# A change to a kernel

A Trainium2 kernel in raw Bass for eight cores. Each change is traced through the code before it is run; then its result is given, and at the end why.

## The reference

~~~python
import numpy as np
import jax
import jax.numpy as jnp
def _softmax(x, axis=-1):
    return jax.nn.softmax(x, axis=axis)
def _gelu(x):
    return jax.nn.gelu(x, approximate=True)
def _silu(x):
    return jax.nn.silu(x)
def _sigmoid(x):
    return jax.nn.sigmoid(x)
def _layernorm(x, axis=-1, eps=1e-5):
    m = jnp.mean(x, axis=axis, keepdims=True)
    v = jnp.var(x, axis=axis, keepdims=True)
    return (x - m) / jnp.sqrt(v + eps)
def _scatter_add(tgt, idx, src, axis=0):
    return tgt.at[idx].add(src)
def _segment_sum(src, seg, n):
    return jax.ops.segment_sum(src, seg, n)
kernel_name = 'mk_prb_d1_jaxref_1024_58c630'
def setup_inputs(seed: int = 0):
    np.random.seed(seed)
    _w = jnp.asarray
    def _L0_attn_setup():
        import math
        import jax, jax.numpy as jnp
        import numpy as np
        N_HEADS = 16
        D_EMBED = 1024
        key = jax.random.key(seed)
        ks = jax.random.split(key, 5)
        b, l, d = (2, 2048, D_EMBED)
        return {'x': jax.random.normal(ks[0], (b, l, d), dtype=jnp.float32), 'w_in': jax.random.normal(ks[1], (3 * d, d), dtype=jnp.float32) * 0.02, 'b_in': jax.random.normal(ks[2], (3 * d,), dtype=jnp.float32) * 0.02, 'w_out': jax.random.normal(ks[3], (d, d), dtype=jnp.float32) * 0.02, 'b_out': jax.random.normal(ks[4], (d,), dtype=jnp.float32) * 0.02}
    _L0_attn_in = _L0_attn_setup()
    def _L0_ffn_setup():
        import jax, jax.numpy as jnp
        import numpy as np
        TOP_K = 2
        key = jax.random.key(seed)
        ks = jax.random.split(key, 6)
        B, T, H, E, F = (2, 2048, 1024, 8, 4096)
        s = 0.02
        return {'hidden_states': jax.random.normal(ks[0], (B, T, H), dtype=jnp.float32), 'router_w': jax.random.normal(ks[1], (E, H), dtype=jnp.float32) * s, 'w1': jax.random.normal(ks[2], (E, F, H), dtype=jnp.float32) * s, 'b1': jax.random.normal(ks[3], (E, F), dtype=jnp.float32) * s, 'w2': jax.random.normal(ks[4], (E, H, F), dtype=jnp.float32) * s, 'b2': jax.random.normal(ks[5], (E, H), dtype=jnp.float32) * s}
    _L0_ffn_in = _L0_ffn_setup()
    _d = {
        "L0_attn_x": _L0_attn_in["x"],
        "L0_attn_w_in": _L0_attn_in["w_in"],
        "L0_attn_b_in": _L0_attn_in["b_in"],
        "L0_attn_w_out": _L0_attn_in["w_out"],
        "L0_attn_b_out": _L0_attn_in["b_out"],
        "L0_ffn_router_w": _L0_ffn_in["router_w"],
        "L0_ffn_w1": _L0_ffn_in["w1"],
        "L0_ffn_b1": _L0_ffn_in["b1"],
        "L0_ffn_w2": _L0_ffn_in["w2"],
        "L0_ffn_b2": _L0_ffn_in["b2"],
    }
    _x0 = _d["L0_attn_x"]
    _d["L0_attn_x"] = jax.random.normal(jax.random.fold_in(jax.random.key(seed), 1), (8, 2048, 1024), dtype=_x0.dtype)
    del _x0
    return _d
def reference(L0_attn_x, L0_attn_w_in, L0_attn_b_in, L0_attn_w_out, L0_attn_b_out, L0_ffn_router_w, L0_ffn_w1, L0_ffn_b1, L0_ffn_w2, L0_ffn_b2):
    def _L0_attn_ref(x, w_in, b_in, w_out, b_out):
        import math
        import jax, jax.numpy as jnp
        import numpy as np
        N_HEADS = 16
        D_EMBED = 1024
        b, l, d = x.shape
        h = N_HEADS
        scale = 1.0 / math.sqrt(d // h)
        x_proj = (x @ w_in.T + b_in).reshape(b, l, h, -1)
        q, k, v = jnp.split(x_proj, 3, axis=-1)
        att = jnp.einsum('blhd,bmhd->blmh', q, k) * scale
        att = jax.nn.softmax(att, axis=2)
        opt = jnp.einsum('blmh,blhd->blhd', att, v).reshape(b, l, d)
        return opt @ w_out.T + b_out
    def _L0_ffn_ref(hidden_states, router_w, w1, b1, w2, b2):
        import jax, jax.numpy as jnp
        import numpy as np
        TOP_K = 2
        x = hidden_states
        router_logits = jnp.einsum('bth,eh->bte', x, router_w)
        topk_values, topk_indices = jax.lax.top_k(router_logits, TOP_K)
        topk_weights = jax.nn.softmax(topk_values.astype(jnp.float32), axis=-1).astype(x.dtype)
        h1 = jnp.einsum('bth,efh->btef', x, w1) + b1
        h1 = jax.nn.gelu(h1, approximate=False)
        expert_outputs = jnp.einsum('btef,ehf->bteh', h1, w2) + b2
        gather_idx = topk_indices[..., None]
        topk_expert_outputs = jnp.take_along_axis(expert_outputs, gather_idx, axis=2)
        mixed_output = jnp.sum(topk_expert_outputs * topk_weights[..., None], axis=2)
        return mixed_output
    x = L0_attn_x
    xn = _layernorm(x, axis=-1)
    x = x + _L0_attn_ref(xn, L0_attn_w_in, L0_attn_b_in, L0_attn_w_out, L0_attn_b_out) + _L0_ffn_ref(xn, L0_ffn_router_w, L0_ffn_w1, L0_ffn_b1, L0_ffn_w2, L0_ffn_b2)
    return x
~~~

## The kernel

This version passes the check below. Parts that the changes do not touch are left out, as marked.

~~~python
import numpy as np
import concourse.bass as bass
import concourse.bacc as bacc
import concourse.mybir as mybir
from concourse.bass_utils import run_bass_kernel_spmd
F32 = mybir.dt.float32
BF16 = mybir.dt.bfloat16
I32 = mybir.dt.int32
AF = mybir.ActivationFunctionType
ALU = mybir.AluOpType
AX = mybir.AxisListType.X
ds = bass.ds
T = 2048
D = 1024
NH = 16
E = 8
F = 4096
ND = 8
NC = 32
NTT = 16
NS = 2 * T
NW = 16
CAP = 456
TAIL = CAP - 256
NXT = NW * 2 + NW * TAIL // 128
NT = 32
NB = 7
HB = NB * 128
HC = HB + NS + CAP
EPS = 1e-5
NOROW = 1 << 20
GROUPS = [list(range(6, 19)), list(range(19, 32)), list(range(0, 6)) + list(range(32, 39))]
PIECES = [(6, 13), (13, 19), (19, 26), (26, 32), (0, 6), (32, 39)]
STORE_ORDER = [4, 0, 1, 2, 3, 5]
def visit_rounds():
    def threes(head):
        starts = list(range(head, NC, 3))
        return ([list(range(head))] if head else []) + [list(range(i, min(i + 3, NC))) for i in starts]
    todo = [threes(1), threes(2), threes(0)]
    return [(g, todo[g][i]) for i in range(len(todo[0])) for g in ((0, 2, 1) if i == len(todo[2]) - 1 else (0, 1, 2))
            if i < len(todo[g])]
ROUNDS = visit_rounds()
def tile_order():
    order, ready, k = [], [], 0
    for g in range(NW):
        order += [2 * g, 2 * g + 1]
        while k < NXT - 2 * NW and k * 128 < (g + 1) * TAIL:
            order.append(2 * NW + k)
            k += 1
        ready.append(len(order))
    return order, ready
XORDER, XREADY = tile_order()
def placed_by(q):
    if q == 5:
        return NW
    return min(NW, E + (PIECES[q][1] * 128 - 1) // (CAP // 2 + 1))
def pieces_from(w):
    return [q for q, (a, b) in enumerate(PIECES[:5]) if w * CAP <= a * 128 < (w + 1) * CAP]
WPOS = [8196 + g * CAP * 4 for g in range(13)] + [2724 + g * CAP * 4 for g in range(3)]
HST1 = 0
HW0 = 31908
LN_ACT = (0, 2, 3, 5, 6, 8, 9, 11, 13)
def tiles_of_x(g):
    if g >= 13:
        return []
    a, b = WPOS[g] - 16384, WPOS[g] + CAP * 4 - 16384
    return [t for t in range(NTT) if a < (t + 1) * 1024 and t * 1024 < b]
def tile_parts(i):
    if i < 2 * NW:
        return [(i // 2, i % 2 * 128, 0, 128)]
    r0, parts = (i - 2 * NW) * 128, []
    for g in range(r0 // TAIL, (r0 + 127) // TAIL + 1):
        a, b = max(r0, g * TAIL), min(r0 + 128, (g + 1) * TAIL)
        parts.append((g, 256 + a - g * TAIL, a - r0, b - a))
    return parts
def gather_plan():
    plan, n = [], 0
    for tt in range(NTT):
        while n < NXT:
            g = max(w for w, _, _, _ in tile_parts(XORDER[n]))
            if g >= 13 or any(t > tt - 3 for t in tiles_of_x(g)) or n + 1 > 4 * (tt + 1):
                break
            n += 1
        plan.append(n)
    return plan
SORTED_BY = gather_plan()
LN_DVE = tuple(tt for tt in range(NTT) if tt not in LN_ACT)
WITHIN = "VectorE clamps every value of the table to this range"
def windows_at(n):
    first = SORTED_BY[-1]
    return [w for w in range(NW) if min(max(XREADY[w] + 1, first + w), NXT + 1) == n]
def cst_parts():
    e = np.arange(E, dtype=np.float32)
# ... lines 94 to 96 left out
    def rep(a):
        return np.broadcast_to(np.asarray(a, np.float32).reshape(1, -1), (128, np.size(a)))
    parts = [
        ("e8", rep(np.tile(8.0 - e, NTT))),
# ... lines 101 to 104 left out
        ("t32", rep(t * 128)),
        ("s32", t[None, :] * 128 + p[:, None]),
        ("p7", np.repeat(p[:, None], 7, axis=1)),
        ("b7", rep(np.arange(1, 8))),
        ("i128", rep(p)),
        ("tt32", rep(np.tile(np.arange(NTT), 2))),
        ("p1", p[:, None] + 1.0),
        ("tok", np.arange(NTT, dtype=np.float32)[None, :] * 128 + p[:, None]),
    ]
    return parts
CST = cst_parts()
NCST = sum(a.shape[1] for _, a in CST)
def build_nc():
    nc = bacc.Bacc("TRN2", target_bir_lowering=False)
    nc.disable_value_cache = True
    def dram_in(name, shape):
        return nc.dram_tensor(name, shape, F32, kind="ExternalInput").ap()
    d_x = dram_in("x", [T, D])
    d_wv = dram_in("wvr", [128, 8192])
    d_wo = dram_in("wor", [128, 8192])
    d_bvc = dram_in("bvc", [128, ND])
    d_b2b = dram_in("b2b", [E + 1, D])
    d_rout = dram_in("rout", [128, ND * E])
    d_w1 = dram_in("w1r", [NC, 128, 8192])
    d_b1c = dram_in("b1c", [128, E * NC])
    d_w2 = dram_in("w2r", [NC, 128, 8192])
    d_tri = dram_in("tri", [128, 384])
    d_cst = dram_in("cst", [128, NCST])
    d_out = nc.dram_tensor("out", [T, D], F32, kind="ExternalOutput").ap()
    d_xn = nc.dram_tensor("xn", [T, D], BF16, kind="Internal").ap()
    d_base = nc.dram_tensor("base", [T, D], F32, kind="Internal").ap()
    d_z = nc.dram_tensor("z", [T, D], F32, kind="Internal").ap()
    d_of = nc.dram_tensor("of", [NS, 4], I32, kind="Internal").ap()
    d_h = [nc.dram_tensor(f"h{q}", [128, NC, (b - a) * 128], BF16, kind="Internal").ap()
           for q, (a, b) in enumerate(PIECES)]
    A = nc.alloc_sbuf_tensor
    big = A("big", [128, 32768], F32).ap()
    ring = A("ring", [128, 32768], BF16).ap()
    hr = A("hr", [128, HC], BF16).ap()
    tri = A("tris", [128, 384], BF16).ap()
    b1w = A("b1w", [128, NC * NW], F32).ap()
    mask = A("mask", [128, 39], F32).ap()
    pay = A("pay", [128, 32 * 4], I32).ap()
    row_of = A("row_of", [128, NT * 4], I32).ap()
    zero = A("zero", [128, 1], F32).ap()
    slots = A("slots", [128, 4 * NTT], I32).ap()
    rows = A("rows", [128, NXT], I32).ap()
    tabs = A("tabs", [128, 4 * NW + NT + 3 * NB], I32).ap()
    tb_pe, tb_n = tabs[:, 0:NW], tabs[:, NW:2 * NW]
    tb_h, tb_b1 = tabs[:, 2 * NW:3 * NW], tabs[:, 3 * NW:4 * NW]
    tb_e2 = tabs[:, 4 * NW:4 * NW + NT]
    tb_hb = tabs[:, 4 * NW + NT:4 * NW + NT + NB]
    tb_yb = tabs[:, 4 * NW + NT + NB:4 * NW + NT + 2 * NB]
    tb_wb = tabs[:, 4 * NW + NT + 2 * NB:]
    xnT = big[:, 0:8192].bitcast(BF16)
    xnr = big[:, 8192:16384].bitcast(BF16)
    def x_tile(tt):
        return big[:, 16384 + tt * 1024:16384 + (tt + 1) * 1024]
    XW = ND * CAP
    xw = [big[:, a:a + XW // 2].bitcast(BF16) for a in WPOS]
    def xw_part(g, at, n):
        return xw[g].rearrange("p (c t) -> p c t", c=ND)[:, :, at:at + n]
    hst = [hr, big[:, HST1:HST1 + HC // 2].bitcast(BF16)]
    hw = [big[:, HW0 + i * CAP // 2:HW0 + (i + 1) * CAP // 2].bitcast(BF16) for i in range(3)]
    wvm = ring[:, 16384:24576]
    wo = ring[:, 24576:32768]
    stage = [ring[:, 24576 + i * 1024:24576 + (i + 1) * 1024] for i in range(8)]
    tmp = ring[:, 8192:16384].bitcast(F32)
    used = [0]
    def temp(n):
        used[0] += n
        return tmp[:, used[0] - n:used[0]]
    cst_all = temp(NCST)
    cst, at = {}, 0
    for name, a in CST:
        cst[name] = cst_all[:, at:at + a.shape[1]]
        at += a.shape[1]
    b1c = hr[:, 3584:3584 + 2 * E * NC].bitcast(F32)
# ... lines 183 to 207 left out
    lof, hif, rwf = temp(32), temp(32), temp(NXT)
    assert used[0] <= 4096, used[0]
    iden, ltri, ones = tri[:, 0:128], tri[:, 128:256], tri[:, 256:384]
    rout = hr[:, 384:448]
# ... lines 212 to 217 left out
    PSB = [nc.alloc_psum_tensor(f"P{i}", [128, 1024], F32).ap() for i in range(4)]
    bank = [PSB[i // 2][:, (i % 2) * 512:(i % 2 + 1) * 512] for i in range(8)]
    tb16 = [bank[i].bitcast(BF16) for i in range(4)]
    LGP, TRP, RWP = bank[2], bank[3], bank[2]
# ... lines 222 to 265 left out
    v_y = sem("v_y")
    v_out = sem("v_out")
    a_zero = sem("a_zero")
    a_sd = sem("a_sd")
    a_xn = sem("a_xn")
# ... lines 271 to 281 left out
            bank_of[n] = b
            bank_free[n] = last.get(b)
            last[b] = n + 1
    visits = []
    for r, (g, ks) in enumerate(ROUNDS):
        for i, v in enumerate(GROUPS[g]):
            visits.append((v, ks, 2 * r + (0 if i < PIECES[2 * g][1] - PIECES[2 * g][0] else 1)))
    last_visit = {}
    seen, first_visit, final_visit = set(), set(), {}
    for m, (v, ks, n) in enumerate(visits):
        for k in ks:
            last_visit[k] = m + 1
        if v not in seen:
            first_visit.add(m)
        seen.add(v)
        final_visit[v] = m + 1
    piece_end = {}
    for m, (v, ks, n) in enumerate(visits):
        piece_end[n] = m + 1
    NV = len(visits)
    TILES_FREE = [[i for i in range(9, 31) if (min((i + 1) * 1024, HW0) - 8196 - 1) // (CAP * 4) == w]
                  for w in range(NW)]
    TILES_LATE = [6, 7, 8, 31]
    FIRST = [i for w in range(NW) for i in TILES_FREE[w]] + TILES_LATE + list(range(6))
    assert sorted(FIRST) == list(range(NT))
    FINAL = sorted(range(NT), key=lambda i: max(final_visit[i], final_visit[38]))
    def h_stored(c, q):
        return dma_h[c % 2][q], 16 * (c // 2 + 1)
    with nc.Block() as blk:
        @blk.tensor
        def _(t):
            def logits(tt):
                if tt in LN_ACT:
                    t.wait_ge(a_xT, LN_ACT.index(tt) + 1)
                else:
                    t.wait_ge(v_xT, LN_DVE.index(tt) + 1)
                for d in range(ND):
                    mm = t.matmul(LGP[:, tt * 8:tt * 8 + 8], xnT[:, d * T + tt * 128:d * T + tt * 128 + 128],
                                  rout[:, d * E:(d + 1) * E], start=(d == 0), stop=(d == ND - 1))
                mm.then_inc(pe_log, 1)
            t.wait_ge(dma_const, 16 * 4)
            for tt in range(NTT):
                t.wait_ge(a_xn, tt + 1)
                for d in range(ND):
                    mm = t.transpose(tbx[tt % 4][:, d * 128:(d + 1) * 128],
                                     xnr[:, tt * D + d * 128:tt * D + (d + 1) * 128], iden)
                mm.then_inc(pe_tr, 1)
                if tt >= 3:
                    logits(tt - 3)
            for tt in range(NTT - 3, NTT):
# ... lines 332 to 335 left out
            def row_numbers():
                t.wait_ge(v_lo, 1)
                for j in range(32):
                    mm = t.matmul(RWP[:, 0:2 * NXT], oh_lo[:, j * 128:(j + 1) * 128],
                                  tok_hi[:, j * 2 * NXT:(j + 1) * 2 * NXT], start=(j == 0), stop=(j == 31))
                mm.then_inc(pe_rows, 1)
            t.wait_ge(dma_wo, 64)
            for ic in range(ND + 1):
                pr = PSB[2 + ic % 2]
                if ic < ND and ic % 2 == 0:
                    t.wait_ge(dma_wv[ic // 2], 16)
                if ic == 6:
# ... lines 348 to 367 left out
            def sorted_x(n, i):
                t.wait_ge(dma_rb[n % 8], 16 * (n // 8 + 1))
                if n == 0:
                    t.wait_ge(v_wT, 2)
                if n >= 4 and n % 2 == 0:
                    t.wait_ge(v_xw, n // 2 - 1)
                if n >= 4 and n % 2 == 1:
                    t.wait_ge(a_xw, n // 2 - 1)
                for d in range(ND):
                    mm = t.transpose(tb16[n % 4][:, d * 128:(d + 1) * 128],
                                     stage[n % 8][:, d * 128:(d + 1) * 128], iden)
                mm.then_inc(pe_xt, 1)
            er, sr = [], []
            PE = [mybir.EngineType.PE]
            def load_registers():
                t.wait_ge(v_tab, 1)
                _, regs = nc.values_load_multi_w_load_instructions(
                    tb_pe[0:1, :], engines=PE, min_val=0, max_val=7 * 1024, skip_runtime_bounds_check_because=WITHIN)
                er.extend(regs)
                _, nn = nc.values_load_multi_w_load_instructions(
                    tb_n[0:1, :], engines=PE, min_val=1, max_val=CAP, skip_runtime_bounds_check_because=WITHIN)
                for w in range(NW):
                    s_w = t.shape_register(w)
                    t.move_shape([s_w], [[(1, nn[w])]])
                    sr.append(s_w)
            sorted_tiles = 0
            for tt in range(NTT):
# ... lines 395 to 401 left out
                for d in range(ND):
                    for j in range(2):
                        t.matmul(pr[:, j * 512:(j + 1) * 512],
                                 xnT[:, d * T + tt * 128:d * T + tt * 128 + 128],
                                 wvm[:, d * 1024 + j * 512:d * 1024 + j * 512 + 512],
                                 start=(d == 0), stop=False)
                if tt == 0:
                    t.wait_ge(v_wT, 2)
                    t.wait_ge(a_mg, 9)
                for j in range(2):
                    mm = t.matmul(pr[:, j * 512:(j + 1) * 512], wTe[0:10, tt * 128:(tt + 1) * 128],
                                  b2e[0:10, j * 512:(j + 1) * 512], start=False, stop=True)
                mm.then_inc(pe_at, 1)
                if tt == 6:
# ... lines 416 to 420 left out
            def weights(c, w):
                if w == 0:
                    r = t.alloc_register(f"chunk{c}")
                    t.reg_mov(r, (c % 4) * 8192)
                    chunk_base[c] = t.snap(r, min_val=0, max_val=3 * 8192)
                aps = [ring[:, ds(er[w] + chunk_base[c] + d * 128, 128)] for d in range(ND)]
                for a in aps:
                    t.lower_ap(a, for_matmul_weights=True)
                return aps
            def window(c, w, wt):
                n = c * NW + w
                if w == 0:
                    t.wait_ge(dma_ring[c % 4], 64 * (c // 4 + 1))
                if c == 0:
                    t.wait_ge(v_xw, (XREADY[w] + 1) // 2)
                    t.wait_ge(a_xw, XREADY[w] // 2)
                if bank_free[n] is not None:
                    t.wait_ge(a_h, bank_free[n])
                elif c == 0:
# ... lines 440 to 445 left out
                mm.then_inc(pe_h, 1)
            nc.disable_value_cache = False
            wt = weights(0, 0)
            for n in range(sorted_tiles, NXT + 2):
# ... lines 450 to 455 left out
            for n in range(NW, NC * NW):
                ahead = weights((n + 1) // NW, (n + 1) % NW) if n + 1 < NC * NW else None
                window(n // NW, n % NW, wt)
                wt = ahead
# ... lines 460 to 462 left out
            t.wait_ge(a_h, NC * NW)
            for m, (v, ks, n) in enumerate(visits):
                if m == 0 or visits[m - 1][2] != n:
                    t.wait_ge(dma_hp[n % 2], 16 * (n // 2 + 1))
# ... lines 467 to 471 left out
                pr = PSB[m % 4]
                q = [i for i, (a, b) in enumerate(PIECES) if a <= v < b][0]
                nt = PIECES[q][1] - PIECES[q][0]
                for ki, k in enumerate(ks):
                    h0 = ki * nt * 128 + (v - first) * 128
                    for j in range(2):
                        w0 = (k % 4) * 8192 + j * 512
                        if v < NT:
                            rhs = ring[:, ds(e2[v] + w0, 512)]
                        else:
                            rhs = ring[:, w0 + (v - NT + 1) * 1024:w0 + (v - NT + 1) * 1024 + 512]
                        mm = t.matmul(pr[:, j * 512:(j + 1) * 512], hp[n % 2][:, h0:h0 + 128], rhs,
                                      start=(ki == 0), stop=(ki == len(ks) - 1))
                mm.then_inc(pe_y, 1)
        @blk.scalar
        def _(s):
            def evict_xT(tt):
                s.wait_ge(pe_tr, tt + 1)
                s.activation(xnT.rearrange("p (c t) -> p c t", c=ND)[:, :, tt * 128:(tt + 1) * 128],
                             tbx[tt % 4].rearrange("p (c t) -> p c t", c=ND), AF.Identity).then_inc(a_xT, 1)
            def deviation(g):
                s.wait_ge(v_mv, g + 1)
                s.activation(sd[:, 2 * g:2 * g + 2], mv.rearrange("p (t k) -> p t k", k=2)[:, 2 * g:2 * g + 2, 1],
                             AF.Sqrt, bias=epsc).then_inc(a_sd, 1)
            s.wait_ge(v_step, 1)
            deviation(0)
            for tt in range(NTT + 2):
                if tt < NTT:
                    if tt % 2 == 0 and tt < NTT - 2:
                        deviation(tt // 2 + 1)
                    s.wait_ge(v_nb, tt // 2 + 1)
# ... lines 503 to 524 left out
            def evict_xw(n, i):
                s.wait_ge(pe_xt, n + 1)
                parts = tile_parts(i)
                for g, _, _, _ in parts:
                    if g >= 13 and "xT" not in freed:
                        s.wait_ge(pe_at, NTT)
                        freed.append("xT")
# ... lines 532 to 539 left out
            def gelu(c, w):
                n = c * NW + w
                s.wait_ge(pe_h, n + 1)
                if n == 0:
                    s.wait_ge(dma_base[NTT - 1], 16)
                if n >= 3:
                    s.wait_ge(v_hc, n - 2)
                s.activation(hw[n % 3], bank[bank_of[n]][:, 0:CAP], AF.Gelu,
                             bias=b1w[:, c * NW + w:c * NW + w + 1]).then_inc(a_h, 1)
            for i in range(2):
                s.wait_ge(dma_xn[i], 16 * ND)
            for n in range(NXT + 2):
                if n < NXT and n % 2 == 1:
                    evict_xw(n, XORDER[n])
                for w in windows_at(n):
                    gelu(0, w)
            def clear(i):
                s.activation(big[:, i * 1024:(i + 1) * 1024], zero.to_broadcast([128, 1024]),
                             AF.Identity).then_inc(a_zero, 1)
            for n in range(NW, NC * NW):
                gelu(n // NW, n % NW)
                if n >= (NC - 1) * NW:
                    for i in TILES_FREE[n % NW]:
                        clear(i)
            s.wait_ge(v_hc, NC * NW)
            for i in TILES_LATE:
                clear(i)
            for q in range(6):
# ... lines 568 to 571 left out
        def _(v):
            steps = [0]
            def step(ins):
                steps[0] += 1
                ins.then_inc(v_step, 1)
                v.wait_ge(v_step, steps[0])
            def c3(ap, k):
                return ap.rearrange("p (t k) -> p t k", k=k)
            def bc(ap, n, k):
                return ap.unsqueeze(2).to_broadcast([128, n, k])
            def bcm(ap, n, k):
                return ap.unsqueeze(1).to_broadcast([128, n, k])
            v.memset(cum[0], 0.0)
            v.memset(cum[1], 0.0)
# ... lines 586 to 590 left out
            def stats(g):
                for tt in (2 * g, 2 * g + 1):
                    xt = x_tile(tt)
                    v.wait_ge(dma_x[tt], 16)
                    v.bn_stats(bnst[:, tt * 12:tt * 12 + 6], xt[:, 0:512])
                    step(v.bn_stats(bnst[:, tt * 12 + 6:tt * 12 + 12], xt[:, 512:1024]))
                    ins = v.bn_aggr(mv[:, 2 * tt:2 * tt + 2], bnst[:, tt * 12:tt * 12 + 12])
                ins.then_inc(v_mv, 1)
            def scales(g):
                v.wait_ge(a_sd, g + 1)
                step(v.reciprocal(rstd[:, 2 * g:2 * g + 2], sd[:, 2 * g:2 * g + 2]))
                v.scalar_tensor_tensor(nb[:, 2 * g:2 * g + 2], c3(mv, 2)[:, 2 * g:2 * g + 2, 0], -1.0,
                                       rstd[:, 2 * g:2 * g + 2], ALU.mult, ALU.mult).then_inc(v_nb, 1)
            def evict_xT(tt):
                v.wait_ge(pe_tr, tt + 1)
                v.tensor_copy(xnT.rearrange("p (c t) -> p c t", c=ND)[:, :, tt * 128:(tt + 1) * 128],
                              tbx[tt % 4].rearrange("p (c t) -> p c t", c=ND)).then_inc(v_xT, 1)
# ... lines 608 to 616 left out
            v.wait_ge(pe_log, NTT)
            e8 = cst["e8"]
            step(v.tensor_copy(lg, LGP[:, 0:128]))
            step(v.reduce_max(m1, c3(lg, 8), axis=AX))
# ... lines 621 to 633 left out
            step(v.tensor_copy(cum[0][:, 64:192], TRP[:, 128:256]))
            for i, k in enumerate((1, 2, 4, 8)):
                a, b = cum[i % 2], cum[(i + 1) % 2]
                step(v.tensor_add(b[:, 64:192], a[:, 64:192], a[:, 64 - 8 * k:192 - 8 * k]))
            incl = cum[0]
            cnt = incl[:, 184:192]
            v.tensor_add(rk, TRP[:, 0:128], incl[:, 56:184])
            step(v.tensor_tensor(c3(kc, 9), bc(cnt, 8, 9), bcm(cst["k9"], 8, 9), ALU.is_gt))
            step(v.reduce_sum(kf, c3(kc, 9), axis=AX))
            step(v.tensor_scalar_max(kr, kf, 1.0))
# ... lines 644 to 648 left out
            step(v.tensor_copy(ofc[0][:, 25:32], kf[:, 0:7]))
            for i, k in enumerate((1, 2, 4)):
                a, b = c3(ofc[i % 2], 16), c3(ofc[(i + 1) % 2], 16)
                step(v.tensor_add(b[:, :, 8:16], a[:, :, 8:16], a[:, :, 8 - k:16 - k]))
# ... lines 653 to 664 left out
            rs, cs, gs, vs = (sf8[:, i * 32:(i + 1) * 32] for i in range(4))
            v.tensor_copy(slots[:, 32:64], cs)
            step(v.tensor_tensor(c3(cw, 8), bcm(cst["m8"], 32, 8), bc(vs, 32, 8), ALU.mult))
            step(v.tensor_tensor(c3(cw, 8), c3(cw, 8), bc(rs, 32, 8), ALU.is_le))
            step(v.reduce_sum(ci, c3(cw, 8), axis=AX))
            v.tensor_add(gs, gs, ci)
            step(v.tensor_mul(vs, vs, ci))
            step(v.tensor_sub(pf, rs, vs))
            v.tensor_scalar(cs, gs, float(TAIL - 256), float(NW * 256 - 256), ALU.mult, ALU.add)
            step(v.scalar_tensor_tensor(rs, gs, 256.0, pf, ALU.mult, ALU.add))
            step(v.scalar_tensor_tensor(cs, pf, 256.0, cs, ALU.is_ge, ALU.mult))
            ps = slots[:, 0:32]
            step(v.tensor_add(ps, rs, cs))
            v.tensor_scalar(hi7, ps, 7, 0, ALU.arith_shift_right, ALU.arith_shift_right)
            step(v.tensor_scalar(lo7, ps, 127, 0, ALU.bitwise_and, ALU.bitwise_or))
            v.tensor_copy(hif, hi7)
            step(v.tensor_copy(lof, lo7))
            i128 = cst["i128"]
            step(v.tensor_tensor(c3(oh_hi, NXT), bcm(i128[:, 0:NXT], 32, NXT), bc(hif, 32, NXT), ALU.is_equal))
            v.wait_ge(dma_xn[0], 16 * ND)
            v.tensor_tensor(c3(oh_lo, 128), bcm(i128, 32, 128), bc(lof, 32, 128), ALU.is_equal)
            v.tensor_scalar_mul(c3(tok_hi, 2 * NXT)[:, :, 0:NXT], c3(oh_hi, NXT), cst["p1"])
            v.tensor_tensor(c3(tok_hi, 2 * NXT)[:, :, NXT:2 * NXT], c3(oh_hi, NXT), bc(cst["tt32"], 32, NXT),
                            ALU.mult).then_inc(v_lo, 1)
            pf4 = pay.bitcast(F32)
            ids = c3(pay, 4)
            wt1, wt2 = c3(pf4, 4)[:, 0:NTT, 2], c3(pf4, 4)[:, NTT:2 * NTT, 2]
            v.memset(ids[:, :, 0:2], NOROW)
            step(v.memset(ids[:, :, 2:4], 0))
            v.tensor_copy(ids[:, 0:NTT, 0], cst["tok"])
            v.tensor_copy(ids[:, NTT:2 * NTT, 1], cst["tok"])
            v.tensor_scalar(hi7, slots[:, 32:64], 7, 0, ALU.arith_shift_right, ALU.arith_shift_right)
            step(v.tensor_scalar(lo7, slots[:, 32:64], 127, 0, ALU.bitwise_and, ALU.bitwise_or))
            v.scalar_tensor_tensor(slots[:, 32:64], lo7, float(NT), hi7, ALU.mult, ALU.add)
            v.wait_ge(a_exp, 1)
            step(v.tensor_scalar_add(den, ex, 1.0))
            step(v.reciprocal(wt1, den))
            step(v.tensor_mul(wt2, ex, wt1))
            v.tensor_tensor(c3(wmf, 8), c3(oh1, 8), bc(wt1, NTT, 8), ALU.mult)
            step(v.tensor_tensor(c3(eq, 8), c3(oh2, 8), bc(wt2, NTT, 8), ALU.mult))
            v.tensor_add(c3(wm, 10)[:, :, 1:9], c3(wmf, 8), c3(eq, 8)).then_inc(v_wm, 1)
            v.wait_ge(pe_rows, 1)
            step(v.tensor_scalar(rwf, RWP[:, NXT:2 * NXT], 128.0, -1.0, ALU.mult, ALU.add))
            step(v.tensor_add(rwf, rwf, RWP[:, 0:NXT]))
            step(v.tensor_scalar(cw[:, 0:NXT], rwf, 0.0, float(NOROW), ALU.is_lt, ALU.mult))
            v.tensor_add(rows, rwf, cw[:, 0:NXT]).then_inc(v_rows, 1)
            v.wait_ge(v_rows, 1)
            step(v.tensor_tensor(c3(cw[:, 0:NW * 7], 7), bcm(wb[:, 1:8], NW, 7), bc(cst["wn"], NW, 7), ALU.is_le))
            step(v.reduce_sum(ew, c3(cw[:, 0:NW * 7], 7), axis=AX))
            v.tensor_add(endc, cnt, off)
            step(v.tensor_mul(ac, wb, we8))
            step(v.tensor_sub(ac, off, ac))
            step(v.tensor_tensor(c3(ohw, 8), bcm(cst["e0"], NW, 8), bc(ew, NW, 8), ALU.is_equal))
            step(v.tensor_tensor(c3(sel, 8), c3(ohw, 8), bcm(ac, NW, 8), ALU.mult))
            step(v.reduce_sum(sf, c3(sel, 8), axis=AX))
# ... lines 720 to 722 left out
            step(v.reduce_sum(wf, c3(sel, 8), axis=AX))
            step(v.tensor_mul(cw[:, 0:NW], cst["wn"], wf))
            step(v.tensor_add(sf, sf, cw[:, 0:NW]))
            step(v.tensor_sub(nf, nf, sf))
            step(v.tensor_tensor(nf, nf, wf, ALU.min))
            v.tensor_scalar(tb_n, nf, 1.0, float(CAP), ALU.max, ALU.min)
            v.tensor_scalar(tb_h, sf, float(NS), float(HB), ALU.min, ALU.add)
            v.tensor_scalar_mul(tb_pe, ew, 1024.0)
            v.tensor_scalar_mul(tb_b1, ew, float(NC))
            step(v.tensor_tensor(c3(cw[:, 0:NT * 7], 7), bcm(off[:, 1:8], NT, 7), bc(cst["t32"], NT, 7), ALU.is_le))
            step(v.reduce_sum(et, c3(cw[:, 0:NT * 7], 7), axis=AX))
            v.tensor_scalar_mul(tb_e2, et, 1024.0)
            step(v.tensor_tensor(c3(cw[:, 0:NT * 7], 7), bcm(off[:, 1:8], NT, 7), bc(cst["s32"], NT, 7), ALU.is_le))
            step(v.reduce_sum(es, c3(cw[:, 0:NT * 7], 7), axis=AX))
            v.tensor_tensor(mask[:, 0:NT], es, et, ALU.is_equal)
# ... lines 738 to 744 left out
            step(v.scalar_tensor_tensor(gt, tbf, 128.0, off[:, 1:8], ALU.mult, ALU.is_lt))
            step(v.scalar_tensor_tensor(es[:, 0:7], tbf, 128.0, cst["p7"], ALU.mult, ALU.add))
            step(v.tensor_tensor(c3(cw[:, 0:49], 7), bcm(off[:, 1:8], 7, 7), bc(es[:, 0:7], 7, 7), ALU.is_le))
            step(v.reduce_sum(et[:, 0:7], c3(cw[:, 0:49], 7), axis=AX))
            step(v.tensor_tensor(et[:, 0:7], et[:, 0:7], cst["b7"], ALU.is_equal))
            v.tensor_mul(mask[:, NT:39], et[:, 0:7], gt).then_inc(v_tab, 1)
            v.wait_ge(pe_wt, 1)
# ... lines 752 to 754 left out
            DVE = [mybir.EngineType.DVE]
            _, hb = nc.values_load_multi_w_load_instructions(
                tb_hb[0:1, :], engines=DVE, min_val=HB, max_val=HB + NS - 128, skip_runtime_bounds_check_because=WITHIN)
            _, hc = nc.values_load_multi_w_load_instructions(
                tb_h[0:1, :], engines=DVE, min_val=HB, max_val=HB + NS, skip_runtime_bounds_check_because=WITHIN)
            freed = []
            def evict_xw(n, i):
# ... lines 762 to 783 left out
            def place_h(c, w):
                n = c * NW + w
                if c >= 2:
                    for q in pieces_from(w):
                        v.wait_ge(*h_stored(c - 2, q))
                v.wait_ge(a_h, n + 1)
                if n >= 1:
                    v.wait_ge(v_hc, n)
                v.tensor_copy(hst[c % 2][:, ds(hc[w], CAP)], hw[n % 3]).then_inc(v_hc, 1)
            def copy_bounds(c):
                v.wait_ge(v_hc, (c + 1) * NW)
                if c >= 2:
                    v.wait_ge(*h_stored(c - 2, 5))
                for b in range(NB):
                    v.tensor_copy(hst[c % 2][:, b * 128:(b + 1) * 128],
                                  hst[c % 2][:, ds(hb[b], 128)]).then_inc(v_bc, 1)
            for n in range(SORTED_BY[-1], NXT + 4):
                if n < NXT and n % 2 == 0:
                    evict_xw(n, XORDER[n])
                for w in windows_at(n - 2):
                    place_h(0, w)
            copy_bounds(0)
            def weigh_masks():
                _, wb = nc.values_load_multi_w_load_instructions(
                    tb_wb[0:1, :], engines=DVE, min_val=2, max_val=(NT - 1) * 4 + 2,
                    skip_runtime_bounds_check_because=WITHIN)
                wrow = row_of.bitcast(F32)
                v.wait_ge(dma_of, 16)
                v.tensor_mul(mask[:, 0:NT], mask[:, 0:NT], c3(wrow, 4)[:, :, 2])
                for b in range(NB):
                    v.tensor_mul(mask[:, NT + b:NT + b + 1], mask[:, NT + b:NT + b + 1], wrow[:, ds(wb[b], 1)])
# ... lines 815 to 823 left out
            prev = {}
            for m, (vi, ks, n) in enumerate(visits):
                v.wait_ge(pe_y, m + 1)
                if m in first_visit and vi == GROUPS[2][0]:
                    for q in range(6):
                        v.wait_ge(*h_stored(NC - 1, q))
                mk = mask[:, vi:vi + 1]
                if vi >= NT:
                    yt = big[:, ds(yb[vi - NT], 1024)]
                    v.wait_ge(v_y, m)
                    v.scalar_tensor_tensor(yt, PSB[m % 4], mk, yt, ALU.mult, ALU.add).then_inc(v_y, 1)
                    bound = m + 1
                    continue
                yt = big[:, vi * 1024:(vi + 1) * 1024]
                if m in first_visit:
                    v.wait_ge(dma_y0[vi], 16)
                else:
                    v.wait_ge(v_y, max(prev[vi], bound))
                v.scalar_tensor_tensor(yt, PSB[m % 4], mk, yt, ALU.mult, ALU.add).then_inc(v_y, 1)
                prev[vi] = m + 1
            for j, i in enumerate(FINAL):
                v.wait_ge(dma_zg[j % NTT], 16 * (j // NTT + 1))
                yt = big[:, i * 1024:(i + 1) * 1024]
                v.tensor_add(yt, yt, ring[:, j % NTT * 2048:(j % NTT + 1) * 2048].bitcast(F32)).then_inc(v_out, 1)
        @blk.gpsimd
        def _(g):
            g.dma_start(tri, d_tri).then_inc(dma_const, 16)
            g.dma_start(rout, d_rout).then_inc(dma_const, 16)
            g.dma_start(bvc, d_bvc).then_inc(dma_const, 16)
            g.dma_start(b2e[1:10, :], d_b2b).then_inc(dma_const, 16)
            g.dma_start(cst_all, d_cst).then_inc(dma_cst, 16)
            g.dma_start(b1c, d_b1c).then_inc(dma_cst, 16)
            def row4(ap):
                return ap.rearrange("p (a n) -> p a n", a=4)
            def load_chunk(r, quarters=range(4)):
                src = d_w1[r] if r < NC else d_w2[r - NC]
                for i in quarters:
                    if r >= 4 and r < 36:
                        g.wait_ge(pe_h, min((r - 3) * NW + 4 * i, NC * NW))
                        if r >= NC and i == 1:
                            for q in range(6):
                                g.wait_ge(*h_stored(r - 4, q))
                    elif r >= 36:
                        g.wait_ge(pe_y, min(last_visit[r - 36] + 2 * i, NV))
                    g.dma_start(ring[:, (r % 4) * 8192 + i * 2048:(r % 4) * 8192 + (i + 1) * 2048],
                                src[:, i * 2048:(i + 1) * 2048]).then_inc(dma_ring[r % 4], 16)
            g.wait_ge(dma_x[10], 16)
            for i in range(4):
                g.dma_start(wo[:, i * 2048:(i + 1) * 2048], d_wo[:, i * 2048:(i + 1) * 2048]).then_inc(dma_wo, 16)
            for i in range(4):
                g.dma_start(wvm[:, i * 2048:(i + 1) * 2048],
                            d_wv[:, i * 2048:(i + 1) * 2048]).then_inc(dma_wv[i], 16)
            load_chunk(0)
            def gather_xn(n):
                if n >= 8:
                    g.wait_ge(pe_xt, n - 7)
                i = XORDER[n]
                g.indirect_dma_start(stage[n % 8], None, d_xn,
                                     bass.IndirectOffsetOnAxis(ap=rows[:, i:i + 1], axis=0),
                                     bounds_check=T - 1, oob_is_err=False).then_inc(dma_rb[n % 8], 16)
            g.wait_ge(v_rows, 1)
            for i in range(2):
                g.wait_ge(dma_xn[i], 16 * ND)
# ... lines 887 to 890 left out
            g.wait_ge(pe_wt, 1)
            for n in range(16, SORTED_BY[-1] + 8):
                if n % 4 == 0 and n < 32:
                    load_chunk(1, [n // 4 - 4])
                gather_xn(n)
            g.wait_ge(pe_at, NTT)
            load_chunk(2)
            for n in range(SORTED_BY[-1] + 8, NXT):
                gather_xn(n)
            g.wait_ge(pe_xt, NXT)
            load_chunk(3)
            g.wait_ge(v_wm, 1)
            for r in range(4, 8):
                load_chunk(r)
                for j in range(8 * (r - 4), 8 * (r - 3)):
                    g.indirect_dma_start(
                        d_of, bass.IndirectOffsetOnAxis(ap=slots[:, 32 + j:33 + j], axis=0),
                        pay[:, 4 * j:4 * j + 4], None).then_inc(dma_sc, 16)
            for r in range(8, NC + 3):
                load_chunk(r)
            def row_index(i, k):
                return bass.IndirectOffsetOnAxis(ap=row_of[:, 4 * i + k:4 * i + k + 1], axis=0)
            g.wait_ge(dma_of, 16)
            for j, i in enumerate(FIRST):
                if i == 0:
                    load_chunk(NC + 3)
                g.wait_ge(a_zero, j + 1)
                g.indirect_dma_start(big[:, i * 1024:(i + 1) * 1024], None, d_base, row_index(i, 0),
                                     bounds_check=T - 1, oob_is_err=False).then_inc(dma_y0[i], 16)
            for r in range(NC + 4, 2 * NC):
                load_chunk(r)
            for i in FINAL:
                g.wait_ge(v_y, max(final_visit[i], final_visit[38]))
                g.indirect_dma_start(d_z, row_index(i, 1), big[:, i * 1024:(i + 1) * 1024], None,
                                     bounds_check=T - 1, oob_is_err=False).then_inc(dma_z, 16)
            def gather_z(j):
                g.indirect_dma_start(ring[:, j % NTT * 2048:(j % NTT + 1) * 2048].bitcast(F32), None, d_z,
                                     row_index(FINAL[j], 0), bounds_check=T - 1,
                                     oob_is_err=False).then_inc(dma_zg[j % NTT], 16)
            g.wait_ge(dma_z, 16 * NT)
            for j in range(NTT):
                gather_z(j)
            for j, i in enumerate(FINAL):
                g.wait_ge(v_out, j + 1)
                g.indirect_dma_start(d_out, row_index(i, 0), big[:, i * 1024:(i + 1) * 1024], None,
                                     bounds_check=T - 1, oob_is_err=False).then_inc(dma_out, 16)
                if j + NTT < NT:
                    gather_z(j + NTT)
            g.wait_ge(dma_out, 16 * NT)
        @blk.sync
        def _(sy):
            for tt in range(NTT):
                sy.dma_start(x_tile(tt), d_x[tt * 128:(tt + 1) * 128, :]).then_inc(dma_x[tt], 16)
            for tt in range(NTT):
                sy.wait_ge(a_xn, tt + 1)
                sy.dma_start(d_xn[tt * 128:(tt + 1) * 128, :], xnr[:, tt * D:(tt + 1) * D]).then_inc(dma_xn[tt // ND], 16)
            for tt in range(NTT):
                sy.wait_ge(v_base, tt + 1)
                sy.dma_start(d_base[tt * 128:(tt + 1) * 128, :], x_tile(tt)).then_inc(dma_base[tt], 16)
            def load_h(n):
                r, i = n // 2, n % 2
                g, ks = ROUNDS[r]
                q = 2 * g + i
                if n >= 2:
                    sy.wait_ge(pe_y, piece_end[n - 2])
                else:
                    for k in range(6):
                        sy.wait_ge(*h_stored(NC - 2, k))
                for c in (ks[-1], ks[-1] - 1):
                    if c >= 0:
                        sy.wait_ge(*h_stored(c, q))
                nt = PIECES[q][1] - PIECES[q][0]
                sy.dma_start(hp[n % 2][:, 0:len(ks) * nt * 128].rearrange("p (k n) -> p k n", k=len(ks)),
                             d_h[q][:, ks[0]:ks[-1] + 1, :]).then_inc(dma_hp[n % 2], 16)
            for c in range(NC):
                if c == 12:
                    sy.wait_ge(dma_sc, 16 * 32)
                    sy.dma_start(row_of.rearrange("p (t k) -> p t k", k=4),
                                 d_of.rearrange("(p t) k -> p t k", p=128)).then_inc(dma_of, 16)
                if c == NC - 1:
                    load_h(0)
                    load_h(1)
                for q in STORE_ORDER:
                    a, b = PIECES[q]
                    sy.wait_ge(v_hc, c * NW + placed_by(q))
                    if q == 5:
                        sy.wait_ge(v_bc, (c + 1) * NB)
                        h0 = 0
                    else:
                        h0 = HB + a * 128
                    sy.dma_start(d_h[q][:, c, :],
                                 hst[c % 2][:, h0:h0 + (b - a) * 128]).then_inc(dma_h[c % 2][q], 16)
            for n in range(2, 2 * len(ROUNDS)):
                load_h(n)
    return nc
_CACHE = {}
def _prep(inputs):
    w_in = np.asarray(inputs["L0_attn_w_in"], np.float32)
    b_in = np.asarray(inputs["L0_attn_b_in"], np.float32)
    w_out = np.asarray(inputs["L0_attn_w_out"], np.float32)
    b_out = np.asarray(inputs["L0_attn_b_out"], np.float32)
    rw = np.asarray(inputs["L0_ffn_router_w"], np.float32)
    w1 = np.asarray(inputs["L0_ffn_w1"], np.float32)
    b1 = np.asarray(inputs["L0_ffn_b1"], np.float32)
    w2 = np.asarray(inputs["L0_ffn_w2"], np.float32)
    b2 = np.asarray(inputs["L0_ffn_b2"], np.float32)
    wv = w_in.reshape(NH, 192, D)[:, 128:192, :].reshape(D, D)
    bv = b_in.reshape(NH, 192)[:, 128:192].reshape(D)
    asc = np.ascontiguousarray
    wvr = asc(wv.reshape(ND, 128, ND, 128).transpose(1, 2, 0, 3)).reshape(128, 8192)
    wor = asc(w_out.T.reshape(ND, 128, D).transpose(1, 0, 2)).reshape(128, 8192)
    bvc = asc(bv.reshape(ND, 128).T)
    b2b = asc(np.concatenate([b2, b_out[None, :]], axis=0))
    rout = asc(rw.T.reshape(ND, 128, E).transpose(1, 0, 2)).reshape(128, ND * E)
    w1r = asc(w1.reshape(E, NC, 128, ND, 128).transpose(1, 4, 0, 3, 2)).reshape(NC, 128, 8192)
    b1c = asc(b1.reshape(E, NC, 128).transpose(2, 0, 1)).reshape(128, E * NC)
    w2r = asc(w2.reshape(E, D, NC, 128).transpose(2, 3, 0, 1)).reshape(NC, 128, 8192)
    k = np.arange(128)
    tri = np.concatenate([np.eye(128), k[:, None] < k[None, :], np.ones((128, 128))], axis=1)
    cst = asc(np.concatenate([a for _, a in CST], axis=1).astype(np.float32))
    return dict(wvr=wvr, wor=wor, bvc=bvc, b2b=b2b, rout=rout, w1r=w1r, b1c=b1c, w2r=w2r,
                tri=asc(tri.astype(np.float32)), cst=cst)
def kernel(**inputs):
    x = np.ascontiguousarray(np.asarray(inputs["L0_attn_x"], np.float32))
    w = _prep(inputs)
    if "nc" not in _CACHE:
        _CACHE["nc"] = build_nc()
    nc = _CACHE["nc"]
    in_maps = [dict(x=np.ascontiguousarray(x[c]), **w) for c in range(8)]
    res = run_bass_kernel_spmd(nc, in_maps, core_ids=list(range(8)))
    return np.stack([np.asarray(res.results[c]["out"]) for c in range(8)], axis=0)
~~~

## The check

Each version is built for the chip and then run in the instruction-level simulator with its race detector on. The run must end, and the outputs must be finite and agree with the reference within bounds. A version can fail by a data race, a semaphore race, a deadlock, NaN or inf, wrong values, a read of memory that it has not written, or a refusal by the build. The simulator fills memory that was never written with NaN and refuses most reads of bytes that still belong to an earlier tile. The race detector takes semaphore waits and drains, with what follows from them, as order. Queue order serves between TensorE's matmuls and transposes, except in the row-tile case below; on another engine it does not order a compute instruction's write after an earlier compute instruction's read, whatever the distance. It also counts as data races, when nothing orders them, two engines on one PSUM bank and 32-partition quadrant, reads included; two matmuls from different row tiles of one tiling mode into one bank and quadrant; and two Pool instructions in which different Q7 cores both read or both write the same 16 partitions, the cores being counted from each operand's start partition. A wait on an engine's compute instruction covers its earlier compute instructions. Most reads of SBUF or PSUM bytes last written under another tensor's name are refused, padding included.

## Change 1, to the kernel above

~~~diff
--- before.py
+++ after.py
@@ -37,6 +37,7 @@
         starts = list(range(head, NC, 3))
         return ([list(range(head))] if head else []) + [list(range(i, min(i + 3, NC))) for i in starts]
     todo = [threes(1), threes(2), threes(0)]
+    todo[0][-2:] = [[NC - 4, NC - 3], [NC - 2, NC - 1]]
     return [(g, todo[g][i]) for i in range(len(todo[0])) for g in ((0, 2, 1) if i == len(todo[2]) - 1 else (0, 1, 2))
             if i < len(todo[g])]
 ROUNDS = visit_rounds()
@@ -133,7 +134,7 @@
     d_out = nc.dram_tensor("out", [T, D], F32, kind="ExternalOutput").ap()
     d_xn = nc.dram_tensor("xn", [T, D], BF16, kind="Internal").ap()
     d_base = nc.dram_tensor("base", [T, D], F32, kind="Internal").ap()
-    d_z = nc.dram_tensor("z", [T, D], F32, kind="Internal").ap()
+    d_z = nc.dram_tensor("z", [NS, D], F32, kind="Internal").ap()
     d_of = nc.dram_tensor("of", [NS, 4], I32, kind="Internal").ap()
     d_h = [nc.dram_tensor(f"h{q}", [128, NC, (b - a) * 128], BF16, kind="Internal").ap()
            for q, (a, b) in enumerate(PIECES)]
@@ -302,9 +303,12 @@
     TILES_FREE = [[i for i in range(9, 31) if (min((i + 1) * 1024, HW0) - 8196 - 1) // (CAP * 4) == w]
                   for w in range(NW)]
     TILES_LATE = [6, 7, 8, 31]
-    FIRST = [i for w in range(NW) for i in TILES_FREE[w]] + TILES_LATE + list(range(6))
-    assert sorted(FIRST) == list(range(NT))
+    CLEARED = [i for w in range(NW) for i in TILES_FREE[w]] + TILES_LATE + list(range(6))
+    FIRST = list(range(9, 19)) + [6, 7, 8] + list(range(19, NT)) + list(range(6))
+    assert sorted(FIRST) == sorted(CLEARED) == list(range(NT))
     FINAL = sorted(range(NT), key=lambda i: max(final_visit[i], final_visit[38]))
+    def z_place(j):
+        return ring[:, j % NTT * 2048:(j % NTT + 1) * 2048].bitcast(F32)
     def h_stored(c, q):
         return dma_h[c % 2][q], 16 * (c // 2 + 1)
     with nc.Block() as blk:
@@ -689,10 +693,10 @@
             pf4 = pay.bitcast(F32)
             ids = c3(pay, 4)
             wt1, wt2 = c3(pf4, 4)[:, 0:NTT, 2], c3(pf4, 4)[:, NTT:2 * NTT, 2]
-            v.memset(ids[:, :, 0:2], NOROW)
-            step(v.memset(ids[:, :, 2:4], 0))
+            step(v.memset(pay, NOROW))
             v.tensor_copy(ids[:, 0:NTT, 0], cst["tok"])
-            v.tensor_copy(ids[:, NTT:2 * NTT, 1], cst["tok"])
+            v.tensor_copy(ids[:, NTT:2 * NTT, 1], slots[:, 32:32 + NTT])
+            v.tensor_copy(ids[:, 0:NTT, 3], slots[:, 32:32 + NTT])
             v.tensor_scalar(hi7, slots[:, 32:64], 7, 0, ALU.arith_shift_right, ALU.arith_shift_right)
             step(v.tensor_scalar(lo7, slots[:, 32:64], 127, 0, ALU.bitwise_and, ALU.bitwise_or))
             v.scalar_tensor_tensor(slots[:, 32:64], lo7, float(NT), hi7, ALU.mult, ALU.add)
@@ -844,7 +848,7 @@
             for j, i in enumerate(FINAL):
                 v.wait_ge(dma_zg[j % NTT], 16 * (j // NTT + 1))
                 yt = big[:, i * 1024:(i + 1) * 1024]
-                v.tensor_add(yt, yt, ring[:, j % NTT * 2048:(j % NTT + 1) * 2048].bitcast(F32)).then_inc(v_out, 1)
+                v.tensor_add(yt, yt, z_place(j)).then_inc(v_out, 1)
         @blk.gpsimd
         def _(g):
             g.dma_start(tri, d_tri).then_inc(dma_const, 16)
@@ -860,7 +864,7 @@
                 for i in quarters:
                     if r >= 4 and r < 36:
                         g.wait_ge(pe_h, min((r - 3) * NW + 4 * i, NC * NW))
-                        if r >= NC and i == 1:
+                        if i == 1:
                             for q in range(6):
                                 g.wait_ge(*h_stored(r - 4, q))
                     elif r >= 36:
@@ -911,10 +915,12 @@
             def row_index(i, k):
                 return bass.IndirectOffsetOnAxis(ap=row_of[:, 4 * i + k:4 * i + k + 1], axis=0)
             g.wait_ge(dma_of, 16)
-            for j, i in enumerate(FIRST):
+            for i in FIRST:
+                if i == 19:
+                    load_chunk(NC + 3, [0])
                 if i == 0:
-                    load_chunk(NC + 3)
-                g.wait_ge(a_zero, j + 1)
+                    load_chunk(NC + 3, [1, 2, 3])
+                g.wait_ge(a_zero, CLEARED.index(i) + 1)
                 g.indirect_dma_start(big[:, i * 1024:(i + 1) * 1024], None, d_base, row_index(i, 0),
                                      bounds_check=T - 1, oob_is_err=False).then_inc(dma_y0[i], 16)
             for r in range(NC + 4, 2 * NC):
@@ -922,19 +928,18 @@
             for i in FINAL:
                 g.wait_ge(v_y, max(final_visit[i], final_visit[38]))
                 g.indirect_dma_start(d_z, row_index(i, 1), big[:, i * 1024:(i + 1) * 1024], None,
-                                     bounds_check=T - 1, oob_is_err=False).then_inc(dma_z, 16)
+                                     bounds_check=NS - 1, oob_is_err=False).then_inc(dma_z, 16)
             def gather_z(j):
-                g.indirect_dma_start(ring[:, j % NTT * 2048:(j % NTT + 1) * 2048].bitcast(F32), None, d_z,
-                                     row_index(FINAL[j], 0), bounds_check=T - 1,
+                g.indirect_dma_start(z_place(j), None, d_z, row_index(FINAL[j], 3), bounds_check=NS - 1,
                                      oob_is_err=False).then_inc(dma_zg[j % NTT], 16)
             g.wait_ge(dma_z, 16 * NT)
-            for j in range(NTT):
+            for j in range(1, NTT, 2):
                 gather_z(j)
             for j, i in enumerate(FINAL):
                 g.wait_ge(v_out, j + 1)
                 g.indirect_dma_start(d_out, row_index(i, 0), big[:, i * 1024:(i + 1) * 1024], None,
                                      bounds_check=T - 1, oob_is_err=False).then_inc(dma_out, 16)
-                if j + NTT < NT:
+                if j % 2 == 1 and j + NTT < NT:
                     gather_z(j + NTT)
             g.wait_ge(dma_out, 16 * NT)
         @blk.sync
@@ -982,6 +987,11 @@
                                  hst[c % 2][:, h0:h0 + (b - a) * 128]).then_inc(dma_h[c % 2][q], 16)
             for n in range(2, 2 * len(ROUNDS)):
                 load_h(n)
+            sy.wait_ge(dma_z, 16 * NT)
+            for j in range(0, NT, 2):
+                if j >= NTT:
+                    sy.wait_ge(v_out, j - NTT + 1)
+                sy.dma_start(z_place(j), d_z[FINAL[j] * 128:(FINAL[j] + 1) * 128, :]).then_inc(dma_zg[j % NTT], 16)
     return nc
 _CACHE = {}
 def _prep(inputs):
~~~

### Trace

1. Hunks in order.
 - `todo[0][-2:]`: group 0's last chunk lists change.
 - `d_z`: [T, D] becomes [NS, D].
 - `CLEARED` and `FIRST` become two orders; `z_place` is added.
 - `pay`: one memset of NOROW; column 1 of the second half and column 3 of the first half take `slots[:, 32:48]`.
 - The final `tensor_add` reads `z_place(j)`.
 - `load_chunk`: the `h_stored(r - 4, q)` waits at `i == 1` now cover r from 4 to 35.
 - Base gathers: new order, chunk NC+3 loaded in two parts, `a_zero` waits by `CLEARED.index`.
 - z scatter bound becomes NS-1. Gathers use index column 3, for odd j only.
 - Sync loads even j with plain DMAs from `d_z`, on `dma_zg[j % NTT]`.

2. Rounds. `threes(1)` is [0], [1,2,3], ..., [28,29,30], [31], 12 lists. It now ends [28,29], [30,31], so every chunk is still visited once. `todo[2]` has 11 lists, so i=10 gives group 0 [28,29], group 2 [30,31], group 1 [29,30,31]; i=11 gives group 0 [30,31]. The total stays 34 rounds.
 Does a chunk get used before its slot can be refilled? Chunk 30 follows 26, last visited at i=9 in group 1. Chunk 31 follows 27, last visited at i=9 in group 2, and its quarter 3 waits up to 6 visits more. Group 0 at i=10 supplies 13 visits on chunks 28 and 29 before chunk 30 or 31 is needed. No cycle. The PE chunk wait is in left-out lines.

3. `load_h` for [30,31] waits `h_stored(31, q)` and `h_stored(30, q)`; for [28,29] it waits 29 and 28. Each parity is covered. Each `hp` buffer holds at most 3 chunks, and the new lists have 2.

4. `pay`. `step(v.memset(pay, NOROW))` completes before the copies. Column 2 is filled for both halves by `wt1` and `wt2`. Columns 1 and 3 read `slots[:, 32:48]`, written by `v.tensor_copy(slots[:, 32:64], cs)` many steps earlier. The later `scalar_tensor_tensor(slots[:, 32:64], ...)` overwrites them. Is write-after-read closed? The `step` on `lo7` stands between, and its wait covers the earlier copies. All are int32 values below 4096, exact in fp32. The scatters of `pay` follow `v_wm`, which comes later still.

5. Meaning. Slot s goes to `d_of` row lo7*32+hi7, hence `row_of[s & 127, s >> 7]`: tile s>>7, partition s&127. For a token with first slot s1 and second slot s2, slot s2's column 1 is s1, and slot s1's column 3 is s1. The scatter puts tile s2>>7's row into `d_z[s1]`; the gather or load of tile s1>>7 brings `d_z[s1]` back to partition s1&127. Values agree for first-choice slots, and destinations are unique. NOROW = 1048576 exceeds 4095, so it is skipped.

6. Extra `h_stored` waits. r=4: quarter 1 waits for the chunk 0 stores, needing `v_hc` 16 and `copy_bounds(0)`; all gathers have been issued by then. r=7 waits for chunk 3, while sync first needs `dma_sc` at c=12, which r=4 to 7 issue. r=16 waits for chunk 12; `dma_sc` is complete by then. r=34 waits for chunk 30, as before. No cycle. Could the wait be met by store c+2's increments? `place_h(c+2, w)` and `copy_bounds(c+2)` wait for store c of each piece before the data for c+2 exists. Closed.

7. Base gathers. For i = 9..18, `CLEARED.index` follows the free tiles; 6, 7, 8 wait 23, 24, 25; 31 waits 26; 0..5 wait 27..32. Scalar's clears need no base gather in the printed lines (lines 568-571 are unseen). Chunk 35 quarter 0 waits `pe_h` 512, so the PE has left ring slot 3; quarters 1 to 3 come before tiles 0..5, as before.

8. Semaphores of the tail. Even j is issued only by sync, odd j only by gpsimd; j and j+16 share parity and semaphore. j=0 gives 16; j=16 is issued after `v_out` 1, which followed the wait for 16. Middle, j=17: gpsimd issues it after `v_out` 2. Last, j=30: sync waits `v_out` 15, when `z_place(14)` has been read. j=31 is issued after `v_out` 16. Every increment is ordered.

9. Ring and DRAM order. `dma_z` at 512 follows all final `v_y`, hence the last matmuls, so overwriting ring weights is safe. It also orders all scatters into `d_z` before both readers. The plain load has no cast (`z_place` and `d_z` are F32), so it is legal from sync.

10. Which rows of `d_z` exist? The scatters write `d_z[s1]` for the 2048 first-choice slots only. `d_z` now has 4096 rows, and nothing else writes it. Second-choice slots are 2048 rows never written. The odd-j gather skips them, since column 3 of those slots is NOROW and the ring keeps old finite values.

11. The even-j load is `d_z[FINAL[j] * 128:(FINAL[j] + 1) * 128, :]`, all 128 rows with no index. Slots are sorted by expert. Does a tile hold first choices only? `rk` and `incl` rank both choices together, and each expert has about 512 slots from both kinds, so such a load meets second-choice rows. In the simulator these are never-written bytes, filled with NaN.

12. What becomes of them? If nothing refused these reads, `tensor_add(yt, yt, z_place(j))` would make those partitions NaN in `big`. The output scatter uses column 0, NOROW for these slots, so they are dropped. The output itself would be finite; the read of unwritten DRAM remains. The check names a read of memory the version has not written as a failure, and the first such read is sync's load for j=0.

13. Weighing. Orders, deadlock paths and indices close. One certain event remains: plain loads of `d_z` rows that no scatter wrote, on every schedule. It would most likely be reported as a read of unwritten memory, otherwise as NaN on the way in the following add. A pass stays possible if only finite final outputs matter, because column 0's NOROW drops the rows.

Verdict before the run: it reads memory that it has not written, or goes out of bounds (chance of passing: 33 in 100).

### Result

The version produced NaN or inf.

~~~text
NonfiniteError: z has 57344 nan elements, 43.75%
~~~

## Trying a fix

Steps 10 and 11 found this fault. The message's z is `d_z`: 57344 elements at 43.75% make a block of 131072, one 128-row tile of 1024 columns, of which 56 whole rows are second-choice rows that no scatter wrote.

~~~diff
--- before.py
+++ after.py
@@ -697,4 +697,5 @@
             v.tensor_copy(ids[:, 0:NTT, 0], cst["tok"])
             v.tensor_copy(ids[:, NTT:2 * NTT, 1], slots[:, 32:32 + NTT])
+            v.tensor_copy(ids[:, 0:NTT, 1], slots[:, 32 + NTT:64])
             v.tensor_copy(ids[:, 0:NTT, 3], slots[:, 32:32 + NTT])
             v.tensor_scalar(hi7, slots[:, 32:64], 7, 0, ALU.arith_shift_right, ALU.arith_shift_right)
~~~

Column 1 now holds the partner slot for both choices, so the 32 scatters permute all 4096 rows, and `dma_z` at 512 still precedes every reader. Second-choice slots receive finite partner rows, whose sums column 0 drops. The new copy has the neighbouring copies' order: after the memset's `step`, before the overwrite of `slots`. No count or space changes. What remains is a fault in the tail that the NaN hid, which the printed waits make unlikely. Chance of passing: 90 in 100.

The patched version passed the check.

The pass confirms that the unwritten rows of `d_z` were the fault, and the patch cures it: every row now has a writer before the plain loads. It was not run on a chip. It adds no wait and keeps all hunks of the change; it gives up only the skip of first-choice rows, so 2048 more rows are scattered. Those rows serve only to give the plain loads written memory: by the code, column 0 drops the sums made from them, so no output row depends on them. The odd-j gathers still skip second-choice rows, which is harmless. No hunk was tested alone.

## Why change 1 failed

The rule comes from the check and the message: memory never written holds NaN, and a DMA that carries it out of `z` is refused, even where the output scatter later drops the rows.

Before the change, both the scatter and the gather of `d_z` went by token, through columns 1 and 0 with a bound. The gather skipped second-choice slots and named only rows that a scatter had written.

On a chip only stale values would be loaded. The add stays within a partition, and the output scatter drops those rows by column 0's NOROW, so by the code only the checker objects (not run).

The trace in hindsight. The cause was right, but the forecast kind was not: a refused read of unwritten memory was forecast, while the result is NaN found in `z`. Steps 10 and 11 decided it, and they hold. False is step 13, "most likely be reported as a read of unwritten memory"; the report is a `NonfiniteError`. The result also settles step 13's doubt whether finite final outputs would be enough: they are not. The patched version leaves the round, ring and semaphore hunks alone and passes, which supports steps 2 to 9 in the simulator. Step 2 left the PE chunk wait open, as its lines are left out.

To carry over. When an indexed, bounds-checked gather from DRAM scratch becomes a plain load of whole tiles, check that every row of those tiles has been written before the load, by the scatter or by something else, including rows whose results are later dropped.
